# A change to a kernel

A Trainium2 kernel in raw Bass. Each change is traced through the code before it is run; then its result is given, and at the end why.

## The kernel

This version passes the check below. Parts that the changes do not touch are left out, as marked.

~~~python
from contextlib import ExitStack
import concourse.bass as bass
from concourse import mybir
F32 = mybir.dt.float32
F32R = mybir.dt.float32r
BF16 = mybir.dt.bfloat16
F16 = mybir.dt.float16
I32 = mybir.dt.int32
ALU = mybir.AluOpType
ACT = mybir.ActivationFunctionType
AX_X = mybir.AxisListType.X
P = 128
WINDOW = 48
# ... lines 14 to 20 left out
SEG_RING = 1024
# ... lines 22 to 41 left out
def gnn_program(nc, x, src, dst, typ, rel, msg_w, msg_b, upd_w, upd_b, gate_w, gate_b,
                W1l, b1l, W1r, W2l, b2l, W2r, out):
    N, D = x.shape
# ... lines 45 to 47 left out
    DH = D // P
# ... lines 49 to 55 left out
    NG = ceil_div(NCH, GC)
    EB = ceil_div(NG * GC, P)
# ... lines 58 to 60 left out
    WD = max(1, round(DENSE * NG / (SG * DW)))
# ... lines 62 to 71 left out
    AGGW = NB * P + max(WINDOW, WIDE, SGW)
# ... lines 73 to 89 left out
    with ExitStack() as ctx:
# ... lines 91 to 94 left out
        bank = [ctx.enter_context(nc.psum_tensor(f"bank{i}", [P, 512], F32)) for i in range(8)]
# ... lines 96 to 98 left out
        agg = arena[:, 0:DH * AGGW].rearrange("p (h n) -> p h n", h=DH)
# ... lines 100 to 116 left out
        def lent_rows(name, rows=P, widths=pass0_w):
            at = sum(w for n, w in list(widths.items())[:list(widths).index(name)])
            return rows_arena[0:rows, at:at + widths[name]]
        def lent_seg(name, rows=P):
            at = row_w["block_rows"] + sum(w for n, w in list(seg_w.items())[:list(seg_w).index(name)])
            return rows_arena[0:rows, at:at + seg_w[name]]
        type_idx = sb("type_idx", [P, EB * P], I32)
# ... lines 124 to 154 left out
        def lent(name, rows=P):
            at = sum(w for n, w in list(arena_w.items())[:list(arena_w).index(name)])
            return arena[0:rows, at:at + arena_w[name]]
# ... lines 158 to 259 left out
        with nc.Block() as block:
# ... lines 261 to 284 left out
            def _(act):
# ... lines 286 to 295 left out
                for a in (1, 2):
                    act.wait_ge(s_edges[a], 16 * n_edge_dmas)
                    act.copy(rawf[:, a, :], raw[:, a, :]).then_inc(s_rawf[a], 1)
                for a in (1, 2):
                    act.wait_ge(s_edgeT[a], EB)
                    for b in range(0, EB, 4):
                        n = min(4, EB - b) * P
                        last = act.copy((dst_f if a == 1 else type_idx)[:, b * P:b * P + n],
                                        bank[2 * a + b // 4][:, 0:n])
                    last.then_inc(s_dst_cp if a == 1 else s_type_cp, 1)
                for i, n in enumerate(w_order):
                    act.wait_ge(s_wT, i + 1)
                    ps = turned_bank[:, :]
                    for ih in range(DH):
                        o = wT[n][:, ih, :]
                        v = ps[:, ih * D:(ih + 1) * D]
# ... lines 312 to 314 left out
                        last = act.copy(o, v)
# ... lines 316 to 321 left out
            def _(pool):
                done = [0]
                def step(ins):
                    done[0] += 1
                    ins.then_inc(s_pool, 1)
                    pool.wait_ge(s_pool, done[0])
# ... lines 328 to 379 left out
                step(pool.memset(agg, 0.0))
            @block.vector
            def _(dve):
                done = [0]
                def step(ins):
                    done[0] += 1
                    ins.then_inc(s_v, 1)
                    dve.wait_ge(s_v, done[0])
# ... lines 388 to 405 left out
                def window_base():
# ... lines 407 to 411 left out
                    step(dve.tensor_scalar(least[:, 1, :], least[:, 0, :], SLOPE, -float(SLACK), ALU.mult, ALU.add))
                    step(dve.tensor_scalar(least[:, 2, :], least[:, 1, :], 2.0 * SLACK, None, ALU.add))
                    step(dve.tensor_tensor(least[:, 0, :], base0[0:1, :], least[:, 1, :], ALU.is_lt))
                    step(dve.tensor_tensor(least[:, 1, :], base0[0:1, :], least[:, 2, :], ALU.is_gt))
                    step(dve.tensor_tensor(least[:, 0, :], least[:, 0, :], least[:, 1, :], ALU.add))
                    step(dve.tensor_reduce(small[0:1, 3:4], least[:, 0, :], AX_X, ALU.add))
# ... lines 418 to 432 left out
                    step(dve.tensor_reduce(small[:, 0:1], outside[:, :, :].rearrange("p a c -> p (a c)"), AX_X, ALU.add))
                    from_first = outside[:, 0, 0:NDP]
                    step(dve.tensor_tensor(from_first, dst_f[:, C0:C0 + NDP], chunk_first[:], ALU.subtract))
                    step(dve.scalar_tensor_tensor(out=src_dst_key[:], in0=idx_f[:, 1, :], scalar=float(CHUNK_W),
                                                  in1=from_first, op0=ALU.mult, op1=ALU.add))
# ... lines 438 to 444 left out
                    step(dve.tensor_reduce(small[:, 4:5], chunk_out[:, :, :].rearrange("p a c -> p (a c)"), AX_X, ALU.add))
                    step(dve.tensor_tensor(small[:, 0:1], small[:, 0:1], small[:, 4:5], ALU.add))
# ... lines 447 to 455 left out
                    step(dve.tensor_reduce(small[0:1, 5:6], chunk_row[:, :, :].rearrange("p a c -> p (a c)"), AX_X, ALU.add))
                    step(dve.tensor_tensor(small[0:1, 0:1], small[0:1, 0:1], small[0:1, 5:6], ALU.add))
                    dve.tensor_tensor(small[0:1, 0:1], small[0:1, 0:1], small[0:1, 3:4], ALU.add).then_inc(s_viol, 1)
                def window_rounds():
                    dve.wait_ge(s_violT, 1)
                    step(dve.tensor_scalar(small[:, 1:2], bank[6][:, 510:511], 1.0, None, ALU.min))
                    dve.tensor_scalar(rounds_int[:, :], small[0:1, 1:2], float(ROUNDS - 1), 1.0, ALU.mult, ALU.add)
                    dve.tensor_scalar(base_step[:, :], small[:, 1:2], float(WINDOW), None, ALU.mult)
                    step(dve.tensor_scalar(small[:, 2:3], small[:, 1:2], -1.0, 1.0, ALU.mult, ALU.add))
# ... lines 465 to 467 left out
                def logits():
                    dve.wait_ge(s_gate_in, 1)
                    step(dve.tensor_reduce(gate[:, 2, :], rel_rest[:, :, 0:D], AX_X, ALU.add))
                    dve.tensor_scalar(gate[:, 0, :], gate[:, 2, :], gate_bias[:, 0:1], None, ALU.add).then_inc(s_logit, 1)
                def gates():
                    dve.wait_ge(s_exp, 1)
                    step(dve.tensor_scalar(gate[:, 2, :], gate[:, 1, :], 1.0, None, ALU.add))
# ... lines 475 to 571 left out
        def edge_pass(k):
# ... lines 573 to 576 left out
            with ExitStack() as tmp, ExitStack() as rctx:
# ... lines 578 to 599 left out
                else:
# ... lines 601 to 603 left out
                    hT = sb(f"hT{k}", [P, 2, DH, P], F32, tmp)
                    s_h = [lsem(f"s_h{i}") for i in range(HB)]
                    s_hT = lsem("s_hT")
                    s_hT_cp = lsem("s_hTcp")
                    s_z = lsem("s_z")
                    s_z_add = lsem("s_zadd")
                    s_fetched = lsem("s_fetched")
                    pass_sems += s_h + [s_hT, s_hT_cp, s_z, s_z_add, s_fetched]
                    w_r = sb(f"w_r{k}", [P, DH, D], F32, tmp)
                    fetch_weight(Wr, w_r, s_fetched)
                    z_at = [[b for b in range(NB) if b * NG // NB == g] for g in range(NG)]
# ... lines 615 to 618 left out
                with nc.Fori(0, rounds) as _round:
                    with nc.Block() as block:
# ... lines 621 to 632 left out
                        def _(sp):
# ... lines 634 to 642 left out
                            else:
                                for b in range(NB):
                                    if b >= HB:
                                        sp.wait_ge(s_hT, b - HB + 1)
# ... lines 647 to 650 left out
                        def _(act):
                            if first:
                                for g in range(NG):
# ... lines 654 to 656 left out
                                    act.copy(types_h[:, g % 2, :], types_i[:, g % 3, :]).then_inc(s_types_h, 1)
                            else:
                                for b in range(NB):
                                    act.wait_ge(s_hT, b + 1)
                                    if b >= 2:
                                        act.wait_ge(s_z, b - 1)
                                    act.copy(hT[:, b % 2, :, :].rearrange("p h n -> p (h n)"),
                                             bank[6][:, 0:D]).then_inc(s_hT_cp, 1)
                        @block.vector
                        def _(dve):
# ... lines 667 to 704 left out
                            def add_window(g):
# ... lines 706 to 708 left out
                                at = dve.value_load(base_int[0:1, g:g + 1], min_val=0, max_val=N - 1)
                                ps = seg_bank[g % 2][:, 0:DH * WINDOW].rearrange("p (h w) -> p h w", h=DH)
                                if first:
                                    dst_row = seg_row[:, bass.ds(at, WINDOW)]
                                    dve.tensor_tensor(dst_row, dst_row,
                                                      seg_bank[g % 2][0:SETW, DH * WINDOW:(DH + 1) * WINDOW], ALU.add)
                                dst_cols = agg[:, :, bass.ds(at, WINDOW)]
                                dve.tensor_tensor(dst_cols, dst_cols, ps, ALU.add).then_inc(s_add, 1)
                            def z_add(b):
                                dve.wait_ge(s_z, b + 1)
                                dve.tensor_tensor(node_rows[:, b, :], bank[7][:, 0:D], bias[bl][:, :],
                                                  ALU.add).then_inc(s_z_add, 1)
# ... lines 721 to 730 left out
                            else:
                                window_hots(0)
                                zb = 0
                                for g in range(NG):
                                    if g + 1 < NG:
                                        window_hots(g + 1)
                                    for b in z_at[g]:
# ... lines 738 to 742 left out
                            dve.tensor_scalar(base_cur[:, :], base_cur[:, :], base_step[:, 0:1], None,
                                              ALU.add).then_inc(s_add, 1)
                            dve.wait_ge(s_add, NG + 1)
                        @block.tensor
                        def _(pe):
# ... lines 748 to 780 left out
                            def z_turn(b):
                                n = P if b < NFULL else NREM
                                pe.wait_ge(s_h[b % HB], 16 * (b // HB + 1))
                                if b >= 1:
                                    pe.wait_ge(s_hT_cp, b)
# ... lines 786 to 788 left out
                                last.then_inc(s_hT, 1)
                            def z_product(b):
                                pe.wait_ge(s_hT_cp, b + 1)
                                if b >= 1:
                                    pe.wait_ge(s_z_add, b)
                                for h in range(DH):
                                    last = pe.matmul(bank[7][:, 0:D], hT[:, b % 2, h, :], w_r[:, h, :],
                                                     start=(h == 0), stop=(h == DH - 1))
                                last.then_inc(s_z, 1)
# ... lines 798 to 803 left out
                            else:
                                for g in range(NG):
                                    for b in z_at[g]:
# ... lines 807 to 813 left out
        def node_stage(k):
            first, final = k == 0, k == 3
            Wl = ("msg", "W1l", "W2l", "W2l")[k]
            dest = out if final else tables[k]
            norm = first or final
            with ExitStack() as tmp:
# ... lines 820 to 836 left out
                s_vec, s_vT, s_vT_cp, s_o, s_y = (lsem(n) for n in ("s_vec", "s_vT", "s_vTcp", "s_o", "s_y"))
                s_c, s_var, s_std, s_ready = (lsem(n) for n in ("s_c", "s_var", "s_std", "s_ready"))
# ... lines 839 to 841 left out
                s_x1 = [lsem(f"s_x1{i}") for i in range(RB)] if final else []
                spans = [(b, min(BATCH, NB - b)) for b in range(0, NB, BATCH)]
                with nc.Block() as block:
                    @block.sync
                    def _(sp):
# ... lines 847 to 854 left out
                        if final:
                            for b in range(NB):
                                if b >= RB:
                                    sp.wait_ge(s_y, b - RB + 1)
# ... lines 859 to 862 left out
                    def _(act):
# ... lines 864 to 868 left out
                        def finish(i):
                            b0, n = spans[i]
                            if norm:
# ... lines 872 to 874 left out
                        for b in range(NB):
                            if first:
# ... lines 877 to 879 left out
                                act.copy(vT[:, b % 2, :], bank[2 + b % 2][:, 0:D]).then_inc(s_vT_cp, 1)
                            if not norm:
                                act.wait_ge(s_y, b + 1)
                                act.activation(node_rows[:, b, :], node_rows[:, b, :], ACT.Relu).then_inc(s_ready, 1)
# ... lines 884 to 886 left out
                    def _(pool):
                        total = 0
                        for i, (b0, n) in enumerate(spans):
                            if not final:
                                pool.wait_ge(s_a, b0 + n)
                                pool.memset(agg[:, :, b0 * P:(b0 + n) * P], 0.0).then_inc(s_clear, 1)
                            pool.wait_ge(s_ready, b0 + n)
                            total += rows_out(pool, dest, node_rows[:, b0:b0 + n], b0, n, s_store)
                        pool.wait_ge(s_store, 16 * total)
                        if not final:
                            pool.wait_ge(s_clear, len(spans))
                    @block.vector
                    def _(dve):
                        done = [0]
                        def step(ins):
                            track(ins)
                            dve.wait_ge(s_c, done[0])
# ... lines 904 to 918 left out
                        def take(b):
                            dve.wait_ge(s_a, b + 1)
                            ps = bank[b % 2][:, 0:D]
                            if first:
                                if b >= 2:
                                    dve.wait_ge(s_vT, b - 1)
                                step(dve.scalar_tensor_tensor(out=vec[:, b % 2, :], in0=bias["msg"][:, :],
                                                              scalar=s_sum[:, b:b + 1], in1=ps,
                                                              op0=ALU.mult, op1=ALU.add))
                                dve.scalar_tensor_tensor(out=vec[:, b % 2, :], in0=vec[:, b % 2, :],
                                                         scalar=ddst[:, b:b + 1], in1=node_rows[:, b, :],
                                                         op0=ALU.mult, op1=ALU.add).then_inc(s_vec, 1)
                            else:
                                ins = dve.scalar_tensor_tensor(out=node_rows[:, b, :], in0=ps,
                                                               scalar=rdeg[:, b:b + 1], in1=node_rows[:, b, :],
                                                               op0=ALU.mult, op1=ALU.add)
                                if final:
# ... lines 936 to 939 left out
                                    step(dve.tensor_tensor(node_rows[0:n, b, :], node_rows[0:n, b, :],
                                                           x1_in[0:n, b % RB, :], ALU.add))
                                    dve.sem_inc(s_y, 1)
                                    moments(b)
                                else:
                                    ins.then_inc(s_y, 1)
                        def give(b):
                            dve.wait_ge(s_o, b + 1)
                            ps = bank[4 + b % 2][:, 0:D]
                            step(dve.tensor_tensor(node_rows[:, b, :], ps, node_rows[:, b, :], ALU.add))
                            dve.sem_inc(s_y, 1)
                            step(dve.tensor_tensor(node_rows[:, b, :], node_rows[:, b, :], bias["upd"][:, :], ALU.add))
# ... lines 952 to 955 left out
                        def variance(i):
                            b0, n = spans[i]
                            dve.wait_ge(s_c, done[0])
                            step(dve.tensor_scalar(std[:, 0, b0:b0 + n], mv[:, b0:b0 + n, 1], LN_EPS, None, ALU.add))
                            dve.sem_inc(s_var, 1)
                        def normalise(i):
# ... lines 962 to 964 left out
                            for b in range(b0, b0 + n):
                                dve.tensor_scalar(node_rows[:, b, :], node_rows[:, b, :], mv[:, b, 0:1],
                                                  std[:, 2, b:b + 1], ALU.subtract, ALU.mult).then_inc(s_ready, 1)
# ... lines 968 to 981 left out
                        elif final:
# ... lines 983 to 995 left out
                    def _(pe):
# ... lines 997 to 1001 left out
                        def product(b):
                            if b >= 2:
                                pe.wait_ge(s_vec if first else (s_a_free if final else s_y), b - 1)
                            for h in range(DH):
                                last = pe.matmul(bank[b % 2][:, 0:D], agg[:, h, b * P:(b + 1) * P], w_l[:, h, :],
# ... lines 1007 to 1016 left out
                        def update(b):
                            pe.wait_ge(s_vT_cp, b + 1)
                            if b >= 2:
                                pe.wait_ge(s_y, b - 1)
# ... lines 1021 to 1035 left out
                end_of_stage([s_store], stage_sems)
        def one_round_layer(k):
            first, final = k == 0, k == 3
            norm = first or final
            ring = RING0 if first else RING
            table = table0 if first else tables[k - 1]
            dest = out if final else tables[k]
            width = TW if first else D
            Wl = ("msg", "W1l", "W2l", "W2l")[k]
            WORK = WORK0 if first else WORK1
            groups = NG if first else G0
            units = 0 if first else WD * NB
            unit_slot = [3 + u * (groups - 3 - EARLY - (WD - 1)) // units + u // NB for u in range(units)]
            added_slot = [unit_slot[NB * (w + 1) - 1] + 1 for w in range(0 if first else WD)]
# ... lines 1050 to 1056 stand in the diff
            last_window, last_dense = [], []
            for b in range(NB):
                last_window.append(max([w for w in range(windows) if first_dst_at_least(GW * w) < P * (b + 1)
                                        and (first or dst_below(GW * w) > P * b)], default=-1))
                last_dense.append(max([w for w in range(len(added_slot)) if
                                       first_dst_at_least(G0 + SG * DW * w) < P * (b + 1)], default=-1))
            ready = [max(last_quad(last_window[b]) + TURN + 1 if last_window[b] >= 0 else 0, added_slot[last_dense[b]] + 1 if last_dense[b] >= 0 else 0) for b in range(NB)]
            order = sorted(range(NB), key=lambda b: (ready[b], b))
            start = []
            for j, b in enumerate(order):
                start.append(max([ready[b]] + ([start[j - 1] + (3 if first else 1)] if j else []) +
                                 ([start[j - WORK] + 10] if j >= WORK and norm else [])))
            slots = max(start[-1] + (7 if first else 8), groups + TURN)
            def at(slot, after):
                return [j for j in range(NB) if start[j] + after == slot]
            def z_at(slot):
                return [j for j in range(0 if first else NB) if max(0, start[j] - 2) == slot]
# ... lines 1074 to 1078 left out
            def ring_parts(b):
                at = b * P % SEG_RING
                return [at] if at else [0, SEG_RING]
# ... lines 1082 to 1098 left out
            with ExitStack() as tmp:
# ... lines 1100 to 1113 left out
                s_c, s_a, s_take, s_y, s_var, s_std, s_ready = (
                    lsem(n) for n in ("s_c", "s_a", "s_take", "s_y", "s_var", "s_std", "s_ready"))
                s_work = [lsem(f"s_work{i}") for i in range(WORK)] if norm else []
                s_store = [lsem(f"s_store{i}") for i in range(WORK)]
                if first:
# ... lines 1119 to 1138 left out
                    for w in range(windows):
                        reached = (dst_below(GW * w) // P) - SEG_RING // P
                        assert reached < 0 or start[order.index(min(reached, NB - 1))] + 1 < last_quad(w) + TURN
                    staged = lent_seg("staged").bitcast(BF16).rearrange("p (r b w) -> p r b w", r=STAGES, b=NB)
                    seg_ring = lent_seg("seg_ring", 2)
                    ring_at = base_cur[0:1, :].bitcast(I32)
                    s_count_hot, s_count, s_staged, s_counted, s_zeroed, s_type_last = (
                        lsem(n) for n in ("s_count_hot", "s_count", "s_staged", "s_counted", "s_zeroed", "s_type_last"))
                    s_count_out = [lsem(f"s_count_out{i}") for i in range(COUNT_BUFS)]
                    s_rdeg, s_ddst, s_vT, s_vT_cp, s_o = (
                        lsem(n) for n in ("s_rdeg", "s_ddst", "s_vT", "s_vTcp", "s_o"))
                else:
                    rows = lent_rows("rows", P, late_w).rearrange("p (r c f) -> p r c f", r=ring, c=GC)
                    row_pairs = sb(f"row_pairs{k}", [P, ROW_PAIRS, 2, GC, D], F32R, tmp)
                    hot = (rel_pairs_all[:, :, :, :].rearrange("p k a f -> p (k a f)")[:, 0:HOTS * GC * WIDE]
                           .rearrange("p (r c w) -> p r c w", r=HOTS, c=GC))
                    bl = "b1l" if k == 1 else "b2l"
# ... lines 1156 to 1162 stand in the diff
                    h_pairs = sb(f"h_pairs{k}", [P, HALVES, 2, HALF, D], F32R, tmp)
                    wide_counts = sb(f"wide_counts{k}", [P, HALVES, DW, HALF, SGW], F32R, tmp)
                    s_h = [lsem(f"s_h{i}") for i in range(ceil_div(NB, HTILE))]
                    s_tile = [lsem(f"s_tile{i}") for i in range(ATILES)]
                    s_hT, s_hT_cp, s_z = (lsem(n) for n in ("s_hT", "s_hTcp", "s_z"))
                    s_row_hi, s_row_lo = lsem("s_row_hi"), lsem("s_row_lo")
                    s_half_hi, s_half_lo, s_wide, s_tile_read, s_half_used, s_dense_added = (
                        lsem(n) for n in ("s_half_hi", "s_half_lo", "s_wide", "s_tile_read", "s_half_used", "s_dense_added"))
                seg_bank = [bank[4], bank[4]] if first else [bank[4], bank[5]]
                turned = bank[5][:, 0:3 * P] if first else bank[1][:, 0:2 * P]
                relation_bank = [bank[0], bank[1], bank[7]]
# ... lines 1174 to 1180 stand in the diff
                    return work[:, j % WORK, :]
                def tile_of(u):
                    return u // NB * TPW + u % NB // HTILE
                def batch_dmas(i):
                    return out_dmas(i * HTILE, min(HTILE, NB - i * HTILE))
                with nc.Block() as block:
                    @block.gpsimd
                    def _(pool):
                        for g in range(groups):
                            if g >= ring:
                                pool.wait_ge(s_free if first else s_row_lo, g - ring + 1)
                            for c in range(chunks_of(g)):
                                col = g * GC + c
                                pool.indirect_dma_start(
# ... lines 1195 to 1197 left out
                            for i, c in enumerate(pool_rel(g)):
                                col = g * GC + c
                                pool.indirect_dma_start(
                                    out=rel_rows[:, g % ring, i, :], out_offset=None, in_=table_rel[:, :],
                                    in_offset=bass.IndirectOffsetOnAxis(ap=type_idx[:, col:col + 1], axis=0),
                                ).then_inc(s_rows[g % ring], 16)
                    @block.sync
                    def _(sp):
# ... lines 1206 to 1221 left out
                        def store(j):
                            sp.wait_ge(s_ready, j + 1)
                            n, b = rows_of(j), order[j]
                            sp.dma_start(dest[b * P:b * P + n, :], node_tile(j)[0:n, :]).then_inc(s_store[j % WORK], 16)
# ... lines 1226 to 1249 left out
                        if not first:
                            sp.dma_start(w_l[:, :, :], weights[Wl][:, :, :]).then_inc(s_weights, 16)
                            sp.dma_start(w_r[:, :, :], weights[Wr][:, :, :]).then_inc(s_weights, 16)
# ... lines 1253 to 1255 left out
                        for s in range(slots):
# ... lines 1257 to 1260 left out
                                    if i == ND - 1 or (i + 1) % SGC == 0:
                                        store_counts(i // SGC)
                            else:
                                if s == 0:
                                    load_batch(0)
                                    for t in range(ATILES):
                                        load_tile(t)
                                    for i in range(1, len(s_h)):
                                        load_batch(i)
                                for t in range(ATILES, WD * TPW):
                                    if max(half_slot[v] for v in range(len(half_slot)) if tile_of_half(v) == t - ATILES) == s:
                                        load_tile(t)
                            if norm:
# ... lines 1274 to 1280 stand in the diff
                        for i in range(COUNT_BUFS if first else 0):
                            sp.wait_ge(s_count_out[i], 16 * len(range(i, 2 * WD * DW, COUNT_BUFS)))
                    @block.scalar
                    def _(act):
                        def type_offs(g):
                            lo, hi = made_edges(g)
                            n = hi - lo
                            if n:
                                act.wait_ge(s_types[g % TYPES], 16 * (g // TYPES + 1))
                                if g >= 1:
                                    act.wait_ge(s_type_hot, g)
                                n = (chunks_of(g) - len(pool_rel(g))) * P
                                for kk in range(ACT_HOTS):
# ... lines 1294 to 1298 left out
                        def type_hots(g):
                            lo, hi = made_edges(g)
                            n = (chunks_of(g) - len(pool_rel(g))) * P
                            if hi > lo:
                                if g >= 2:
                                    act.wait_ge(s_rel_mm, products(g - 1))
                                for kk in range(ACT_HOTS):
                                    last = act.activation(type_hot[:, g % 2, kk, 0:n], type_off[:, kk, 0:n], ACT.Relu,
                                                          bias=ones[0:RP, 0:1], scale=-1.0)
                                last.then_inc(s_type_hot, 1)
                        def row_highs(g):
# ... lines 1310 to 1312 left out
                            act.copy(row_pairs[:, g % ROW_PAIRS, 0, :, :], rows[:, g % ring, :, :]).then_inc(s_row_hi, 1)
                        def half_highs(v):
# ... lines 1315 to 1320 left out
                            act.copy(h_pairs[:, v % HALVES, 0, 0:n, :], h_res[:, b:b + n, :]).then_inc(s_half_hi, 1)
                            act.wait_ge(s_tile[t % ATILES], 16 * (t // ATILES + 1))
                            act.copy(wide_counts[:, v % HALVES, :, 0:n, :],
# ... lines 1324 to 1327 left out
                        def evacuate(slot):
                            for w in [w for w in range(windows) if last_quad(w) + (2 if first else 1) == slot]:
                                act.wait_ge(s_seg, last_quad(w) + 1)
                                if w >= 2:
                                    act.wait_ge(s_turned, w - 1)
                                act.copy(window_sum[:, w % 2, 0:sum_cols],
                                         seg_bank[w % 2][:, 0:sum_cols]).then_inc(s_evac, 1)
                        def stage_count(i):
# ... lines 1336 to 1338 left out
                            for h, (lo, hi) in enumerate(halves):
                                last = act.copy(staged[:, i % STAGES, lo:hi, :].rearrange("p b w -> p (b w)"),
# ... lines 1341 to 1349 left out
                        for s in range(slots):
                            if first:
                                evacuate(s)
                                for b in at(s, 4):
# ... lines 1354 to 1358 left out
                                for i in counts_at(2 * s):
                                    stage_count(i)
                                for b in at(s, 2):
                                    act.wait_ge(s_vT, b + 1)
                                    if b >= 2:
                                        act.wait_ge(s_o, b - 1)
                                    act.copy(vT[:, b % 2, :], vec_bank).then_inc(s_vT_cp, 1)
                                if s + 2 < NG:
                                    type_hots(s + 2)
                                for b in at(s, 1):
                                    act.wait_ge(s_rdeg, b + 1)
                                    act.activation(ddst[:, b:b + 1], rdeg[:, b:b + 1], ACT.Sqrt).then_inc(s_ddst, 1)
                            if not first:
                                if s == 0:
# ... lines 1373 to 1394 stand in the diff
                        def track(ins):
                            done[0] += 1
                            ins.then_inc(s_c, 1)
                        def step(ins):
                            track(ins)
                            dve.wait_ge(s_c, done[0])
                        if first:
                            dve.memset(types_i, 0)
                            step(dve.memset(msg, 0.0))
                            step(dve.memset(msg[:, :, :, D + 1], 1.0))
                            step(dve.memset(count_most[:], 0.0))
                            step(dve.memset(count[COUNT_BUFS - 1], 0.0))
                            step(dve.memset(seg_ring, 0.0))
                            step(dve.tensor_scalar(ring_at, base_int[:, :], SEG_RING - 1, None, ALU.bitwise_and))
# ... lines 1409 to 1420 left out
                        def message(g, c):
# ... lines 1422 to 1427 left out
                            if c in pool_rel(g):
                                relation = rel_rows[:, g % ring, pool_rel(g).index(c), 0:D + 1]
# ... lines 1430 to 1448 left out
                        def add_window(w):
# ... lines 1450 to 1453 left out
                            if first:
                                at_ring = dve.value_load(ring_at[0:1, GW * w:GW * w + 1], min_val=0, max_val=SEG_RING - 1)
                                dst_row = seg_ring[:, bass.ds(at_ring, WIDE)]
                                dve.tensor_tensor(dst_row, dst_row, turned[0:2, DH * P:(DH + 1) * P], ALU.add)
                            dst_cols = agg[:, :, bass.ds(at_col, WIDE)]
                            dve.tensor_tensor(dst_cols, dst_cols,
                                              turned[:, 0:DH * P].rearrange("p (h w) -> p h w", h=DH),
                                              ALU.add).then_inc(s_add, 1)
# ... lines 1462 to 1469 left out
                        def count_add(i):
# ... lines 1471 to 1485 left out
                            for h, (lo, hi) in enumerate(halves):
                                cols = count[(q + h) % COUNT_BUFS][:, 0:hi - lo, bass.ds(at_col, CHUNK_W)]
                                last = dve.tensor_tensor(cols, cols, staged[:, i % STAGES, lo:hi, :], ALU.add)
# ... lines 1489 to 1500 left out
                        def add_dense(w):
                            dve.wait_ge(s_half_used, (w + 1) * HPW)
                            if windows_now[0]:
                                dve.wait_ge(s_add, windows_now[0])
                            for q in range(DW):
                                g = G0 + SG * (DW * w + q)
                                at_col = dve.value_load(base_int[0:1, g:g + 1], min_val=0, max_val=N - 1)
                                for h in range(DH):
                                    cols = agg[:, h, bass.ds(at_col, SGW)]
                                    last = dve.tensor_tensor(cols, cols, bank[2 + h][:, q * SGW:(q + 1) * SGW], ALU.add)
                                    track(last)
                                dve.wait_ge(s_c, done[0])
                            dve.sem_inc(s_dense_added, 1)
                        def degrees(b):
                            dve.wait_ge(s_a, b + 1)
                            dve.tensor_copy(s_sum[:, b:b + 1], pick_bank[:, 0:1])
                            step(dve.tensor_scalar(degs[:, b:b + 1], pick_bank[:, 1:2], 1.0, None, ALU.max))
                            dve.reciprocal(rdeg[:, b:b + 1], degs[:, b:b + 1]).then_inc(s_rdeg, 1)
                        def clear(b):
                            dve.memset(agg[:, :, b * P:(b + 1) * P], 0.0)
                            for at in ring_parts(b) if first else []:
# ... lines 1522 to 1528 stand in the diff
                                if b >= 2:
                                    dve.wait_ge(s_vT, b - 1)
                                step(dve.scalar_tensor_tensor(out=vec[:, b % 2, :], in0=bias["msg"][:, :],
                                                              scalar=s_sum[:, b:b + 1], in1=ps,
                                                              op0=ALU.mult, op1=ALU.add))
                                dve.scalar_tensor_tensor(out=vec[:, b % 2, :], in0=vec[:, b % 2, :],
                                                         scalar=ddst[:, b:b + 1], in1=node_tile(b),
                                                         op0=ALU.mult, op1=ALU.add).then_inc(s_take, 1)
                            else:
                                dve.wait_ge(s_z, b + 1)
                                other = bias[bl][:, :]
                                if final:
                                    dve.wait_ge(s_work[b % WORK], 16 * (b // WORK + 1))
                                    other = node_tile(b)
                                elif b >= WORK:
                                    dve.wait_ge(s_store[b % WORK], 16 * (b // WORK))
# ... lines 1545 to 1551 stand in the diff
                                dve.sem_inc(s_y, 1)
                            if not final:
                                clear(order[b])
                        def give(b):
                            dve.wait_ge(s_o, b + 1)
                            y = node_tile(b)
                            step(dve.tensor_tensor(y, vec_bank, y, ALU.add))
                            dve.sem_inc(s_y, 1)
                            step(dve.tensor_tensor(y, y, bias["upd"][:, :], ALU.add))
                        def moments(b):
                            step(dve.bn_stats(stats[:, b % 2, :], node_tile(b)))
                            step(dve.bn_aggr(mv[:, b, :], stats[:, b % 2, :]))
                            step(dve.tensor_scalar(mv[:, b, 1:2], mv[:, b, 1:2], LN_EPS, None, ALU.add))
                            dve.reciprocal(rstd[:, 0, b:b + 1], mv[:, b, 1:2]).then_inc(s_var, 1)
                        def normalise(b):
                            dve.wait_ge(s_std, b + 1)
                            dve.tensor_scalar(node_tile(b), node_tile(b), mv[:, b, 0:1], rstd[:, 1, b:b + 1],
                                              ALU.subtract, ALU.mult).then_inc(s_ready, 1)
# ... lines 1570 to 1579 left out
                        for s in range(slots):
                            if first:
                                if s < NG:
                                    message(s, 0)
                                for b in at(s, 1):
# ... lines 1585 to 1589 left out
                                for b in at(s, 3):
# ... lines 1591 to 1594 left out
                                    message(s, 2)
                                if s < NG:
                                    message(s, 3)
                                    window_hots(s)
                                for b in at(s, 1):
                                    take(b)
                                if s + 2 < NG:
                                    type_last(s + 2)
                                for i in counts_at(2 * s - 1):
                                    count_add(i)
                                for i in counts_at(2 * s + 3):
                                    count_hots(i)
                                for w in turned_at(s):
                                    add_window(w)
# ... lines 1609 to 1618 stand in the diff
                                    half_lows(v)
                                for w in turned_at(s):
                                    add_window(w)
                            if not first:
                                for b in at(s, 1):
                                    take(b)
                                    if final:
                                        moments(b)
                            if norm:
                                for b in at(s, 4 if first else 6):
                                    normalise(b)
                        dve.wait_ge(s_c, done[0])
                    @block.tensor
                    def _(pe):
# ... lines 1633 to 1695 left out
                            if b % HALF == 0:
                                pe.wait_ge(s_half_lo, v + 1)
                                pe.wait_ge(s_wide, v + 1)
                            if b == 0 and w:
                                pe.wait_ge(s_dense_added, w)
                            for h in range(DH):
                                for part in range(2):
                                    last = pe.matmul(bank[2 + h][:, 0:DW * SGW],
                                                     h_pairs[:, v % HALVES, part, b % HALF, h * P:(h + 1) * P],
                                                     wide_counts[:, v % HALVES, :, b % HALF, :],
                                                     start=(b == 0 and part == 0), stop=(b == NB - 1 and part == 1))
                            if b == NB - 1 or b % HALF == HALF - 1:
                                last.then_inc(s_half_used, 1)
# ... lines 1709 to 1726 stand in the diff
                            b = order[j]
                            if j == 0 and not first:
                                pe.wait_ge(s_weights, 32)
                            if last_window[b] >= 0:
                                pe.wait_ge(s_add, last_window[b] + 1)
                            if last_dense[b] >= 0:
                                pe.wait_ge(s_dense_added, last_dense[b] + 1)
                            if first:
                                if windows_turned:
                                    pe.wait_ge(s_add, windows_turned)
                                if j >= 1:
                                    pe.wait_ge(s_rdeg, j)
                                parts = ring_parts(b)
# ... lines 1740 to 1749 stand in the diff
                            pe.wait_ge(s_take, b + 1)
                            for h in range(DH):
                                last = pe.transpose(vec_bank[:, h * P:(h + 1) * P],
                                                    vec[:, b % 2, h * P:(h + 1) * P], ident[:])
                            last.then_inc(s_vT, 1)
                        def update(b):
                            pe.wait_ge(s_vT_cp, b + 1)
                            for h in range(DH):
                                last = pe.matmul(vec_bank, vT[:, b % 2, h * P:(h + 1) * P],
                                                 wT["upd"][:, h, :], start=(h == 0), stop=(h == DH - 1))
                            last.then_inc(s_o, 1)
                        windows_turned, picked = 0, 0
                        for s in range(slots):
                            if first:
# ... lines 1764 to 1772 left out
                                for b in at(s, 2):
# ... lines 1774 to 1780 left out
                                for b in at(s, 0):
                                    product(b, windows_turned)
                                    picked = b + 1
                                for b in at(s, 2):
                                    update(b)
                            else:
                                for j in z_at(s):
# ... lines 1788 to 1795 left out
                                for j in at(s, 0):
# ... lines 1797 to 1826 left out
~~~

## The check

Each version is built for the chip and then run in the instruction-level simulator with its race detector on. The run must end, and the outputs must be finite and agree with the reference within bounds. A version can fail by a data race, a semaphore race, a deadlock, NaN or inf, wrong values, a read of memory that it has not written, or a refusal by the build. The simulator fills memory that was never written with NaN and refuses most reads of bytes that still belong to an earlier tile.

## Change 1, to the kernel above

~~~diff
--- before.py
+++ after.py
@@ -1050,7 +1050,8 @@
             windows = ceil_div(groups, GW)
             def last_quad(w):
                 return min(groups, GW * (w + 1)) - 1
-            TURN = 3 if first else 2
+            TURN = 3
+            HT = 3
             HOTS = MSGS if first else 4
             def turned_at(slot):
                 return [w for w in range(windows) if last_quad(w) + TURN == slot]
@@ -1156,7 +1157,7 @@
                     Wr = "W1r" if k == 1 else "W2r"
                     w_l, w_r = wT["msg"], wT["upd"]
                     s_weights = lsem("s_weights")
-                    hT = type_idx[:, 0:2 * D].bitcast(F32).rearrange("p (r f) -> p r f", r=2)
+                    hT = type_idx[:, 0:HT * D].bitcast(F32).rearrange("p (r f) -> p r f", r=HT)
                     h_res = lent_rows("h_res", P, late_w).rearrange("p (b f) -> p b f", b=NB)
                     count_tile = (lent_rows("count_tile", P, late_w).bitcast(BF16)
                                   .rearrange("p (t w b c) -> p t w b c", t=ATILES, w=DW, b=HTILE))
@@ -1174,7 +1175,10 @@
                 vec_bank = bank[6][:, D:2 * D]
                 pick_bank = bank[5][:, 3 * P:3 * P + 2]
                 sum_cols = D + 2 if first else D
-                sum_bank = bank[6] if first else bank[0]
+                def sum_bank(j):
+                    return bank[6] if first else bank[(0, 7)[j % 2]]
+                def turned_h(j):
+                    return bank[6][:, j % 2 * D:j % 2 * D + D]
                 def rows_full(g):
                     return 16 * sum(chunks_of(i) + len(pool_rel(i)) for i in range(g % ring, g + 1, ring))
                 def node_tile(j):
@@ -1274,7 +1278,7 @@
                                 for j in range(NB):
                                     if max(0, start[j] - 2) == s:
                                         load_work(j)
-                            for j in at(s, 6 if first else 7 if norm else 2):
+                            for j in at(s, 6 if first else 7 if norm else 3):
                                 store(j)
                         for i in range(min(WORK, NB)):
                             sp.wait_ge(s_store[i], 16 * len(range(i, NB, WORK)))
@@ -1373,22 +1377,20 @@
                                     row_highs(0)
                                 if s + 1 < groups:
                                     row_highs(s + 1)
+                                evacuate(s)
+                                for j in z_at(s):
+                                    act.wait_ge(s_hT, j + 1)
+                                    if j >= HT:
+                                        act.wait_ge(s_z, j - HT + 1)
+                                    act.copy(hT[:, j % HT, :], turned_h(j)).then_inc(s_hT_cp, 1)
+                                for b in at(s, 2) if not final else []:
+                                    act.wait_ge(s_y, b + 1)
+                                    act.activation(node_tile(b), node_tile(b), ACT.Relu).then_inc(s_ready, 1)
                                 for v in halves_at(s):
                                     half_highs(v)
-                                for j in z_at(s):
-                                    act.wait_ge(s_hT, j + 1)
-                                    if j >= 2:
-                                        act.wait_ge(s_z, j - 1)
-                                    act.copy(hT[:, j % 2, :], bank[6][:, 0:D]).then_inc(s_hT_cp, 1)
                             if final:
                                 for b in at(s, 5):
                                     sqrt_var(b)
-                            elif not first:
-                                for b in at(s, 1):
-                                    act.wait_ge(s_y, b + 1)
-                                    act.activation(node_tile(b), node_tile(b), ACT.Relu).then_inc(s_ready, 1)
-                            if not first:
-                                evacuate(s)
                     @block.vector
                     def _(dve):
                         done = [0]
@@ -1522,7 +1524,7 @@
                                 dve.memset(seg_ring[:, at:at + P], 0.0)
                         def take(b):
                             dve.wait_ge(s_a, b + 1)
-                            ps = sum_bank[:, 0:D]
+                            ps = sum_bank(b)[:, 0:D]
                             if first:
                                 dve.wait_ge(s_ddst, b + 1)
                                 dve.wait_ge(s_work[b % WORK], 16 * (b // WORK + 1))
@@ -1545,7 +1547,7 @@
                                 step(dve.scalar_tensor_tensor(out=node_tile(b), in0=ps,
                                                               scalar=rdeg[:, order[b]:order[b] + 1], in1=other,
                                                               op0=ALU.mult, op1=ALU.add))
-                                step(dve.tensor_tensor(node_tile(b), node_tile(b), bank[7][:, 0:D], ALU.add))
+                                step(dve.tensor_tensor(node_tile(b), node_tile(b), sum_bank(b)[:, D:2 * D], ALU.add))
                                 dve.sem_inc(s_take, 1)
                                 if final:
                                     step(dve.tensor_tensor(node_tile(b), node_tile(b), bias[bl][:, :], ALU.add))
@@ -1609,10 +1611,10 @@
                                 for b in at(s, 3):
                                     moments(b)
                             else:
+                                if s in added_slot:
+                                    add_dense(added_slot.index(s))
                                 if s + 1 < groups:
                                     row_lows(s + 1)
-                                if s in added_slot:
-                                    add_dense(added_slot.index(s))
                                 if s + HOTS - 1 < groups:
                                     window_hots(s + HOTS - 1)
                                 for v in halves_at(s):
@@ -1709,18 +1711,18 @@
                         def z_turn(j):
                             i = order[j] // HTILE
                             pe.wait_ge(s_h[i], 16 * batch_dmas(i))
-                            if j >= 1:
-                                pe.wait_ge(s_hT_cp, j)
+                            if j >= 2:
+                                pe.wait_ge(s_hT_cp, j - 1)
                             for h in range(DH):
-                                last = pe.transpose(bank[6][:, h * P:(h + 1) * P],
+                                last = pe.transpose(turned_h(j)[:, h * P:(h + 1) * P],
                                                     h_res[:, order[j], h * P:(h + 1) * P], ident[:])
                             last.then_inc(s_hT, 1)
                         def z_product(j):
                             pe.wait_ge(s_hT_cp, j + 1)
-                            if j >= 1:
-                                pe.wait_ge(s_take, j)
+                            if j >= 2:
+                                pe.wait_ge(s_take, j - 1)
                             for h in range(DH):
-                                last = pe.matmul(bank[7][:, 0:D], hT[:, j % 2, h * P:(h + 1) * P], w_r[:, h, :],
+                                last = pe.matmul(sum_bank(j)[:, D:2 * D], hT[:, j % HT, h * P:(h + 1) * P], w_r[:, h, :],
                                                  start=(h == 0), stop=(h == DH - 1))
                             last.then_inc(s_z, 1)
                         def product(j, windows_turned):
@@ -1740,10 +1742,12 @@
                                 for at in parts:
                                     pe.matmul(pick_bank, seg_ring[:, at:at + P], ident[0:2, 0:2],
                                               start=(at == parts[0]), stop=(at == parts[-1]))
-                            if j >= 1:
-                                pe.wait_ge(s_y if first else s_take, j)
+                            if first and j >= 1:
+                                pe.wait_ge(s_y, j)
+                            if not first and j >= 2:
+                                pe.wait_ge(s_take, j - 1)
                             for h in range(DH):
-                                last = pe.matmul(sum_bank[:, 0:D], agg[:, h, b * P:(b + 1) * P],
+                                last = pe.matmul(sum_bank(j)[:, 0:D], agg[:, h, b * P:(b + 1) * P],
                                                  w_l[:, h, :], start=(h == 0), stop=(h == DH - 1))
                             last.then_inc(s_a, 1)
                         def turn(b):
~~~

### Trace

**1. The hunks, in order.**
- `TURN` becomes 3 for every layer (it was 2 when not first), and `HT = 3` is new. This moves `turned_at`, `ready`, `start` and `slots`.
- `hT` gets three slots of D columns in `type_idx` instead of two.
- `sum_bank(j)` alternates banks 0 and 7 when not first. `turned_h(j)` alternates the two D-wide halves of bank 6.
- The non-norm store moves from slot +2 to slot +3.
- ACT now does `evacuate`, the hT copies (guard `j >= HT`) and Relu (at +2) before `half_highs`.
- `take` reads `sum_bank(b)` columns 0:D and D:2D.
- DVE does `add_dense` before `row_lows`.
- PE: `z_turn` waits `s_hT_cp >= j-1`. `z_product` waits `s_take >= j-1` and writes `sum_bank(j)[:, D:2*D]`. `product` waits `s_take >= j-1` when not first.

**2. Width and operands.** `vec_bank = bank[6][:, D:2*D]` already exists in a bank of 512 fp32 columns, and `turned` holds DH*P in 2P columns, so DH = 2 and D = 256. The z half, columns 256:512, ends exactly at the 2 KiB bank. hT needs 3*256 = 768 int32 columns of `type_idx`, which has EB*P, so EB must be at least 6. EB's inputs are left out. The copy loop uses `bank[2 * a + b // 4]`, which admits up to 8 blocks. This leaves a small open doubt.

**3. Do the sum banks lose partial sums?** For j=0, `z_product(0)` writes bank 0 columns 256:512 with start at h=0 and stop at h=1. `product(0)` writes columns 0:256 with its own start. The Trainium skill's PSUM page says that a first matmul clears the bits of the whole bank and leaves the data. Each group is issued whole by its function, so neither is open when the other clears bits. Both sums survive.

**4. Does take race with the next writer of its bank?** `take(0)` waits `s_a >= 1` and `s_z >= 1`, so both writers of bank 0 are complete. The next writers are `z_product(2)` and `product(2)`, each waiting `s_take >= 1`. That increment comes after the second `step` of `take(0)`, whose wait proves both reads finished. `take(1)` reads bank 7 while bank 0 is being written. In general the wait j-1 covers take(j-2), the last user of the same bank. The last trip is the same. This closes by bank.

**5. Order of PE work.** `z_product(j)` needs take(j-2), hence product(j-2). The calls at lines 1788 to 1795 and 1797 onward are left out. The old wait needed take(j-1), a stricter condition, in an unchanged call order. Every PE wait in the changed functions is weaker, so they add no cycle there.

**6. hT slots.** Copy 0 writes slot 0, copy 1 slot 1, copy 2 slot 2. Copy 3 reuses slot 0 and waits `s_z >= 1`, that is z_product(0), its reader. Copy j waits j-2, meaning z_product(j-3) is done. `z_product(j)` waits `s_hT_cp >= j+1`. This ordering is complete.

**7. Bank 6: are transpose and copy kept apart?** Lines:
`if j >= 2: pe.wait_ge(s_hT_cp, j - 1)`
`last = pe.transpose(turned_h(j)[:, h * P:(h + 1) * P], ...)`
ACT: `act.wait_ge(s_hT, j + 1)` then `act.copy(hT[:, j % HT, :], turned_h(j))`.

- j=0: PE writes bank 6 columns 0:256 and s_hT becomes 1. ACT may begin copy 0, reading those columns on 128 partitions.
- j=1: `z_turn(1)` waits only on `s_h`, which says that h has been loaded. It writes bank 6 columns 256:512. Nothing in `z_turn` makes it wait for copy 0.
- j=2: it waits `s_hT_cp >= 1`, so copy 0 is done, but copy 1 may be reading columns 256:512 while 0:256 are written.
- Middle j=5: the wait is 4, so copies 0 to 3 are done and copy 4 is free to overlap.

The bytes are disjoint, but the bank and quadrants are equal. The PSUM page says that a TensorE write and a ScalarE read in one bank and quadrant collide even at disjoint columns, with an error and wrong data.

**8. Can another wait order them?** `z_product(0)` waits `s_hT_cp >= 1` on PE. If it precedes `z_turn(1)`, copy 0 is ordered. Turns sit at slot `max(0, start[j] - 2)`. `start` permits steps of 1, so with start[1] = start[0]+1, z_turn(1) belongs to slot start[0]-1. Where z_product stands is in the omitted lines. With such steps, however, the old `s_take >= j` wait would have hung if z_product(j) came ahead of product(j-1), so z_product(j) stands no earlier than slot start[j-1]. Several tiles becoming ready together at the tail give steps of 1 in a non-norm layer, because nothing spaces them wider. Turn j then precedes z_product(j-1), and copy j-1 is unordered. `product` waits on `s_add` and `s_take`, both DVE signals. `s_take` from take(j-2) implies copies through j-2, by its `s_z` wait. Window turns wait on ACT evacuations, which could cover some pairs by luck but not all tail pairs, since tail slots may hold no window. The previous wait `s_hT_cp >= j` closed exactly this overlap, and it is gone.

**9. Does the passing code treat banks as units?** In the first layer, product writes bank 6 columns 0:D and waits `s_y`, raised after `give` has read `vec_bank` in the other half. The pick matmul in bank 5 waits for `s_add` over `turned`. Both waits protect disjoint columns of a shared bank, so step 7 stands out against them.

**10. ACT order.** At slot s, `evacuate(s)` takes windows with last_quad+1 == s, whose matmuls belong to an earlier PE slot. Its `s_turned >= w-1` refers to an older window. Relu(b) at start+2 waits `s_y` from take at start+1. The store at +3 waits `s_ready`, and `slots` reaches start[-1]+8, so every store is issued. take(j) waits `s_store` of j-WORK, whose Relu lies in no later slot than that take for WORK of at least 2. WORK1 is not shown.

**11. DVE order and TURN.** `add_dense` at added_slot waits `s_half_used` for units whose last slot is added_slot-1. Their rows were lowered by DVE in earlier slots, so putting it before `row_lows(s+1)` makes no cycle. `ready` uses the same TURN as `turned_at`, and `product` also waits on `s_add`. `window_sum` reuse keeps its `s_turned` guard.

**12. Weighing.** The sum banks, the hT ring and the reordered ACT and DVE work hold as printed. The fault expected first is bank 6, where the PE transposes tile j while ACT may still read tile j-1 from the other half. It is possible whenever adjacent turns are not separated by `z_product(j-1)` or by another wait that covers the copy. Lesser doubts are the width of `type_idx` and a detector that compares only bytes. The forecast is a PSUM bank conflict.

Verdict before the run: it fails with a data race (chance of passing: 30 in 100).

### Result

The version failed with a data race.

~~~text
PsumBankConflict: PSUM bank conflict (core 0): PE WRITE(bank6) and the earlier Activation READ(bank6) both use PSUM bank 6, partitions 0-31, and nothing orders them: the earlier instruction is Activation instruction #2246 and engine PE is only synchronized with Activation instructions through #2243.
Prior Instruction I-36998 : ACT TensorCopy wait:S[s_z_f1]>=4 out=[dt.float32@type_idx_set:[[896, 128], [1, 256]]] in=[dt.float32@bank6_set:[[512, 128], [1, 256]]]  update:S[s_hTcp_f1]++1
Current Instruction I-41464 :  PE Matmult wait:S[s_hTcp_f1]>=6 out=[dt.float32@bank6_set+256:[[512, 128], [1, 128]]] in=[dt.float32@ident_set:[[128, 128], [1, 128]], dt.float32@rows_arena_set+7936:[[19744, 128], [1, 128]]] start_tensor_calc=True stop_tensor_calc=True is_transpose=True tile_size=(128, 128) tile_position=(0, 0) 
~~~

## Trying a fix

Step 7's fault: `s_z_f1>=4` marks ACT copy 6, reading `bank6` columns 0:256; PE's `s_hTcp_f1>=6` marks `z_turn(7)`, writing at +256. That wait covers copies 0 to 5. The repair must order copy j-1 before turn j, since both halves share one bank.

~~~diff
--- before.py
+++ after.py
@@ -1712,6 +1712,6 @@
                             i = order[j] // HTILE
                             pe.wait_ge(s_h[i], 16 * batch_dmas(i))
-                            if j >= 2:
-                                pe.wait_ge(s_hT_cp, j - 1)
+                            if j >= 1:
+                                pe.wait_ge(s_hT_cp, j)
                             for h in range(DH):
                                 last = pe.transpose(turned_h(j)[:, h * P:(h + 1) * P],
~~~

Turn 7 now waits for seven copies, so copy 6 has finished reading bank 6. Copy j-1 needs only `z_product(j-4)`, a looser demand than the passing kernel's two slots made, so a cycle is unlikely. The sum banks alternate as whole banks and stay guarded by `s_take`. The remaining risk is a second fault hidden behind this one, in the reordered ACT or DVE work or in left-out lines that assume the old `TURN`. Chance of passing: 85 in 100.

The patched version passed the check.

The pass confirms that `pe.wait_ge(s_hT_cp, j)` closes the pair and brings neither a cycle nor a second fault in this check; the patched version was not run on a chip. The patch cures the fault without excess order. It gives up the overlap of a turn with the previous copy, so one half of bank 6 would now be enough for the turns. The rest of change 1 is kept.

## Why change 1 failed

The rule is in the message and in the Trainium skill's PSUM page: two engines must not use one bank and quadrant at once, even at disjoint columns. Before the change, `if j >= 1: pe.wait_ge(s_hT_cp, j)` protected these lines. A chip would be harmed whenever the two overlap in time: the page measured TensorE write with ScalarE read as an error (1004), and colliding readers mostly got wrong data.

The trace in hindsight. Step 7 decided it: it quoted both waits and applied the bank and quadrant rule to disjoint columns.

One step has false words. Step 5 says "Every PE wait in the changed functions is weaker"; `pe.wait_ge(s_hT_cp, j + 1)` and the `s_h` wait are unchanged. Its "unchanged call order" is not shown either: by step 1 the new `TURN` moves `start`, by which the calls are placed. Its conclusion, that no cycle is added there, is borne out by the patched run.

Step 8 rested on left-out lines for "Turn j then precedes z_product(j-1)". The result shows that no other wait ordered the reported pair.

The message settles step 2's doubt: `type_idx` is 896 wide, so 768 columns fit. It also settles step 12's doubt about a detector comparing only bytes. The sum banks and the hT ring of steps 4 and 6 stand in the patched version too.

To carry over. When a change splits a PSUM bank between tiles or relaxes a wait over it, check that any two accesses by different engines to one quadrant of that bank are still ordered, reads included: within one bank and quadrant, disjoint columns do not separate two engines.
